# A change to a kernel

A Trainium2 kernel in raw Bass. Each change is traced through the code before it is run; then its result is given, and at the end why.

## The inputs

From the reference program:

~~~python
kernel_name = 'mk_perceiver_d1_seqx_r4_7ed362'
~~~

The reference program's inputs, by name, type and shape:

~~~text
x: float32 [1, 256, 512]
ctx_2048: float32 [1, 4096, 512]
mask_BxSx4224_bf0: bool [1, 256, 1056]
L0_xattn_wq: float32 [512, 512]
L0_xattn_wk: float32 [512, 512]
L0_xattn_wv: float32 [512, 512]
L0_xattn_wo: float32 [512, 512]
L0_attn_Wqa: float32 [512, 192]
L0_attn_g_qa: float32 [192]
L0_attn_Wqb: float32 [192, 3072]
L0_attn_Wkva: float32 [512, 192]
L0_attn_g_kva: float32 [128]
L0_attn_Wkvb: float32 [128, 4096]
L0_attn_Wo: float32 [2048, 512]
L0_ffn_router_w: float32 [512, 32]
L0_ffn_router_bias: float32 [32]
L0_ffn_w_gate: float32 [32, 512, 256]
L0_ffn_w_up: float32 [32, 512, 256]
L0_ffn_w_down: float32 [32, 256, 512]
L0_ffn_sw_gate: float32 [512, 512]
L0_ffn_sw_up: float32 [512, 512]
L0_ffn_sw_down: float32 [512, 512]
~~~

## The kernel

This version passes the check below. Parts that the changes do not touch are left out, as marked.

~~~python
from contextlib import ExitStack
import numpy as np
import concourse.bass as bass
from concourse import mybir
F32 = mybir.dt.float32
F32R = mybir.dt.float32r
ALU = mybir.AluOpType
ACT = mybir.ActivationFunctionType
AX = mybir.AxisListType.X
P = 128
T = 256
D = 512
# ... lines 13 to 16 left out
HEADS, NOPE, ROPE, VDIM = 16, 128, 64, 128
Q_RANK, KV_RANK = 192, 128
QB = Q_RANK - P
PAIRS = HEADS // 2
E, GROUPS, TOP_GROUPS, TOP, I = 32, 8, 4, 8, 256
# ... lines 22 to 25 left out
LN_EPS, RMS_EPS = 1e-5, 1e-6
XSCALE = 1.0 / float(np.sqrt(D))
MSCALE = float(NOPE + ROPE) ** -0.5
MASKED = -1e30
TAKEN = -3e38
T_WQ, T_WK, T_CT, T_WV, T_CN, T_WO, T_QKV, T_M = 0, 1, 2, 10, 11, 19, 20, 21
T_E = T_M + PAIRS
# ... lines 33 to 36 left out
M_SIZES = (896, 1024)
E_SIZES = (1280, 1024, 768)
C_MASK, C_COS, C_SIN, C_RW, C_BIAS, C_GQ, C_GKV, C_TIE = 0, 256, 512, 768, 896, 960, 1152, 1280
C_END = C_TIE + 2 * GROUPS * GROUPS
# ... lines 41 to 53 left out
class Tile:
    def __init__(self, j, s):
        self.slot = s % 2
        self.loaded = (j + (s // 2 + 1)) * 16
        self.number = j * 2 + s
    def split(self, k):
        return self.number + 1 if k < 2 else self.number + (1 - T_E)
    def free(self, k):
        return self.number - 1 if k < 2 else self.number + (-1 - T_E)
def perceiver_layer(nc, x, small, wq, wk, wv, wo, ctx_t, ctx_n, w_qkv, w_rope, w_mla, w_exp, out):
    with ExitStack() as ctx:
        def sb(name, shape, dt=F32):
# ... lines 66 to 72 left out
        smalls = sb("smalls", [P, C_END])
# ... lines 74 to 107 left out
            if len(shape) == 1:
                return v
            return v.rearrange(f"p ({' '.join(names)}) -> p {' '.join(names)}",
                               **dict(zip(names[1:], shape[1:])))
        q_hi, q_lo = op(0, NC, T), op(1024, NC, T)
        k_hi, k_lo = op(2048, NC, T), op(3072, NC, T)
        v_hi, v_lo = op(4096, 2, D), op(5120, 2, D)
        pt_hi, pt_lo = op(6144, 2, 2, 512), op(8192, 2, 2, 512)
        ot_hi, ot_lo = op(0, NC, T), op(1024, NC, T)
        qc_hi, qc_lo = op(2048, 2, T), op(2560, 2, T)
        ckr_hi, ckr_lo = op(3072, 2, T), op(3840, 2, T)
        kvc_hi, kvc_lo = ckr_hi[:, 0, :], ckr_lo[:, 0, :]
        kr_hi, kr_lo = ckr_hi[:, 1, :], ckr_lo[:, 1, :]
        mqk_hi, mqk_lo = op(4608, 2, 2, T), op(5632, 2, 2, T)
        mq_hi, mq_lo = mqk_hi[:, :, 0, :], mqk_lo[:, :, 0, :]
        mk_hi, mk_lo = mqk_hi[:, :, 1, :], mqk_lo[:, :, 1, :]
        mv_hi, mv_lo = op(7168, 2, 2, T), op(8192, 2, 2, T)
        mpt_hi, mpt_lo = op(9216, 2, 512), op(10240, 2, 512)
        qr_hi, qr_lo = mpt_hi[:, :, 384:512], mpt_lo[:, :, 384:512]
        mo_hi, mo_lo = op(6656, 2, T), op(11264, 2, T)
        h_hi, h_lo = op(0, 2, 512), op(1024, 2, 512)
# ... lines 129 to 135 stand in the diff
        kr_cos, kr_sin = (row(256, ROPE), row(1984, ROPE)), (row(320, ROPE), row(2048, ROPE))
        kr_row = row(384, 256).rearrange("p (h n) -> p h n", h=2)
        pair_probs = row(2176, 768).rearrange("p (h n) -> p h n", h=2)
        last_probs = row(2176, 256), row(2432, 512)
        last_pt_hi, last_pt_lo = (op(9216, 256), op(9472, 512)), (op(10240, 256), op(10496, 512))
        q_raw = scores[:, 1, 0:2048].rearrange("p (h n) -> p h n", h=2)
        q_cos = scores[:, 1, 2048:2304].rearrange("p (h n) -> p h n", h=2)
        q_sin = scores[:, 1, 2304:2560].rearrange("p (h n) -> p h n", h=2)
        q_rope = row(3456, 256).rearrange("p (h n) -> p h n", h=2)
        gate_act = scores[:, 1, 0:1024].rearrange("p (r n) -> p r n", r=2)
        h_row = scores[:, 1, 1024:2048].rearrange("p (r n) -> p r n", r=2)
        score_t = scores[0:E, 1, 3200:3200 + T]
        def route(at, n):
            return scores[:, 1, 2048 + at:2048 + at + n]
        x_loaded = [sem(f"x_loaded{h}") for h in range(2)]
        wq_loaded = [sem(f"wq_loaded{k}") for k in range(2)]
        wq_hi_split = sem("wq_hi_split")
        wq_lo_split = sem("wq_lo_split")
        small_loaded = sem("small_loaded")
        loaded_a = [sem(f"loaded_a{s}") for s in range(2)]
        loaded_b = [sem(f"loaded_b{s}") for s in range(2)]
        hi_split = [sem(f"hi_split{k}") for k in range(3)]
        lo_split = [sem(f"lo_split{k}") for k in range(3)]
# ... lines 159 to 176 left out
        kr_part = sem("kr_part")
        kr_done = sem("kr_done")
# ... lines 179 to 188 left out
        qkv_scaled = sem("qkv_scaled")
# ... lines 190 to 206 left out
        def split_lo(eng, t, k, sizes):
            eng.wait_ge(hi_split[k], t.split(k))
            at, n = OFF[k], sizes[k]
            eng.tensor_tensor(w_lo[:, t.slot, at:at + n], raw[:, t.slot, at:at + n],
                              w_hi[:, t.slot, at:at + n].bitcast(F32), ALU.subtract) \
               .then_inc(lo_split[k], 1)
# ... lines 213 to 217 left out
        def wq_lo(dve, c):
# ... lines 219 to 223 left out
            dve.tensor_tensor(w_lo[:, 0, at:at + 512], raw[:, 0, at:at + 512],
                              w_hi[:, 0, at:at + 512].bitcast(F32), ALU.subtract) \
               .then_inc(lo_split[k] if c % 2 else wq_lo_split, 1)
# ... lines 227 to 239 left out
        def half_hi(act, b, full, hi, h, n, rows=slice(0, P), at=0):
            act.wait_ge(bank_full[b], full)
            to, result = chunks(hi, b, h, rows, at, n)
            act.activation(to, result, ACT.Copy).then_inc(ev_hi, 1)
        def half_lo(dve, b, number, hi, lo, h, n, rows=slice(0, P), at=0):
            dve.wait_ge(ev_hi, number)
            to, result = chunks(lo, b, h, rows, at, n)
            dve.tensor_tensor(to, result, hi[rows, at:at + n, half(h)].bitcast(F32), ALU.subtract) \
               .then_inc(ev_lo, 1)
        def tokens_hi(act, b, full, hi, h):
            for k in range(2):
                half_hi(act, b + k, full, hi, h, 2, at=2 * k)
        def tokens_lo(dve, b, number, hi, lo, h):
            for k in range(2):
                half_lo(dve, b + k, number + k, hi, lo, h, 2, at=2 * k)
        def by_head(v):
            return v.rearrange("p h (d a n) -> p h d a n", d=2, a=2)
        def turn_queries(eng, pair, parts):
            at = pair * P
            cos, sin = (smalls[:, c:c + 2 * P].rearrange("p (h n) -> p h n", h=2) for c in (C_COS, C_SIN))
            eng.tensor_tensor(q_cos, q_raw[:, :, at:at + P], cos, ALU.mult).then_inc(rope_part, 1)
            for a in range(2):
                eng.tensor_tensor(by_head(q_sin)[:, :, :, a, :], by_head(q_raw[:, :, at:at + P])[:, :, :, 1 - a, :],
# ... lines 263 to 268 stand in the diff
            def load(t, src, sizes, first=False):
                for part, k, at, n in ((loaded_a, 0, 0, sizes[0]), (loaded_b, 1, sizes[0], sum(sizes[1:]))):
                    if not first:
                        sp.wait_ge(lo_split[k], t.free(k))
                    sp.dma_start(raw[:, t.slot, OFF[k]:OFF[k] + n], src[:, at:at + n]).then_inc(part[t.slot], 16)
            for h, (at, n) in enumerate(((0, D + P), (D + P, D))):
                sp.dma_start(first_rows[:, at:at + n], x[:, at:at + n]).then_inc(x_loaded[h], 16)
            for c in range(NC):
                at = OFF[c // 2] + (c % 2) * 512
                part = (loaded_b if c // 2 else loaded_a)[0] if c % 2 else wq_loaded[c // 2]
                sp.dma_start(raw[:, 0, at:at + 512], wq[:, c * 512:c * 512 + 512]).then_inc(part, 16)
            load(Tile(0, T_WK), wk, X_SIZES, first=True)
            sp.dma_start(smalls[:, :], small[:, :]).then_inc(small_loaded, 16)
            sp.dma_start(rope_raw, w_rope[:, :, :]).then_inc(rope_w_loaded, 16)
            with sp.Fori(0, NG // 2) as j:
                for s in range(2):
                    load(Tile(j, T_CT + s), ctx_t[bass.ds(j * 2 + s, 1)].squeeze(0), X_SIZES)
            load(Tile(0, T_WV), wv, X_SIZES)
            with sp.Fori(0, NG // 2) as j:
                for s in range(2):
                    load(Tile(j, T_CN + s), ctx_n[bass.ds(j * 2 + s, 1)].squeeze(0), X_SIZES)
            load(Tile(0, T_WO), wo, X_SIZES)
            load(Tile(0, T_QKV), w_qkv, Q_SIZES)
            with sp.Fori(0, PAIRS // 2) as j:
                for s in range(2):
                    load(Tile(j, T_M + s), w_mla[bass.ds(j * 2 + s, 1)].squeeze(0), M_SIZES)
# ... lines 295 to 304 left out
        def _(pe):
# ... lines 306 to 315 left out
            def ready(t, k):
                pe.wait_ge(lo_split[k], t.split(k))
# ... lines 318 to 330 left out
            def project_t(t, first_bank, told=None, split=None):
                for m in range(NC):
                    b = first_bank + m // 2
                    for c in range(NC):
                        if m == 0 and c % 2 == 0:
                            ready(t, c // 2)
                            if split is not None:
                                pe.wait_ge(ev_lo, split + c // 2)
# ... lines 339 to 345 left out
            def project_rows(t, a_hi, a_lo, first_bank, width=512, told=None, split=None, midway=(None, None)):
                for h in range(2):
                    for c in range(NC):
                        if split is not None and c % 2 == 0:
                            pe.wait_ge(ev_lo, split + 2 * h + c // 2)
# ... lines 351 to 361 left out
            def zeros(b, stop):
                pe.matmul(bank[b][:, :].rearrange("p (a b) -> p a b", a=4), zero_r[:, :],
                          zero_r[:, :].unsqueeze(1).broadcast_to([P, 4, P]), start=True, stop=stop)
# ... lines 365 to 462 left out
            project_rows(Tile(0, T_WO), ot_hi, ot_lo, 4, told=used[1], split=V_OT,
# ... lines 464 to 471 left out
            def transpose_kv(h):
                pe.wait_ge(rows_ready, h + 1)
                pe.transpose(bank[5 + h][:, 0:P], kvc_row[:, h, :], ident)
                ins = pe.transpose(bank[5 + h][:, P:2 * P], kr_row[:, h, :], ident)
                ins.then_inc(bank_full[5 + h], 1)
            def qkv_half(h, midway):
                t = Tile(0, T_QKV)
# ... lines 479 to 490 left out
            transpose_half(xn, 0, 0, xn_ready, 3, told=used[1])
            qkv_half(0, midway=lambda: transpose_half(xn, 1, 4, xn_ready, 4))
            qkv_half(1, midway=lambda: transpose_q(0))
            def turned(h, g):
                return h if g else 2 + h
            def rope_queries(h, g, told=None):
                product(bank[turned(h, g)][:, :], (qc_hi[:, 0, half(h)], qc_lo[:, 0, half(h)]),
                        (rope_w[:, 0, g, :], rope_w[:, 1, g, :]), True, False, told)
            def rope_queries_rest(g):
                for k, (a, b) in enumerate(((qc_hi, 0), (qc_hi, 1), (qc_lo, 0))):
                    for h in range(2):
                        ins = pe.matmul(bank[turned(h, g)][:, :], a[rest(h), 1, half(h)], rope_w[rest(h), b, 2 + g, :],
                                        start=False, stop=k == 2)
                        if k == 2:
                            ins.then_inc(bank_full[turned(h, g)], 1)
            pe.wait_ge(rope_w_lo, 2)
            pe.wait_ge(ev_lo, V_C)
            pe.wait_ge(qkv_scaled, 1)
            rope_queries(0, 0, told=used[1])
            transpose_q(1)
            rope_queries(0, 1)
# ... lines 512 to 518 stand in the diff
            def queries(t, hd, start):
                added(qk(hd)[:, 0:T], wcols(t, hd * P, P), (qc_hi[:, 0, :], qc_lo[:, 0, :]), start, False)
            def queries_rest(t, starts):
                for k, (a, b) in enumerate(((w_hi, qc_hi), (w_hi, qc_lo), (w_lo, qc_hi))):
                    for hd in range(2):
                        pe.matmul(qk(hd)[:, 0:T], a[rest(hd), t.slot, 256:384], b[rest(hd), 1, :],
                                  start=starts[hd] and k == 0, stop=False, skip_group_check=True)
            def keys(t, hd):
                added(qk(hd)[:, T:2 * T], wcols(t, 384 + hd * P, P), (kvc_hi, kvc_lo), False, True) \
                    .then_inc(bank_full[4 + 3 * hd], 1)
            def values_project(t):
                for h in range(2):
                    ins = product(bank[6][:, h * T:h * T + T], (kvc_hi[:, half(h)], kvc_lo[:, half(h)]),
                                  wcols(t, 640, T), True, True)
                ins.then_inc(bank_full[6], 1)
            def rope_scores(told=None):
                for h, at, n in ((1, 0, T), (0, T, P)):
                    for a, b in ((qr_hi, kr_hi), (qr_hi, kr_lo), (qr_lo, kr_hi)):
                        for hd in range(2):
                            rows = slice(hd * ROPE, hd * ROPE + ROPE)
                            ins = pe.matmul(bank[2 + hd][:, at:at + n], a[rows, h, :], b[rows, 0:n],
                                            start=h == 1 and a is qr_hi and b is kr_hi, stop=False,
# ... lines 541 to 567 left out
                ready(t, 1)
                for h in halves:
                    for hd in heads:
                        ins = product(bank[h][:, :], (mo_hi[:, hd, half(h)], mo_lo[:, hd, half(h)]),
                                      wcols(t, OFF[1] + hd * 512, 512), first and hd == 0, last and hd == 1)
                    if last:
                        ins.then_inc(bank_full[h], 1)
                if not last and 1 in halves and 1 in heads:
                    ins.then_inc(used[1], 1)
            def pair_step(j, s, first_out=False):
                n = j * (2 * PER_PAIR) + (V_MLA + s * PER_PAIR - 1)
                start = isinstance(j, int) and s == 0
                t, last_out = Tile(j, T_M + s + 1), Tile(j, T_M + s - 1)
                pe.wait_ge(ev_lo, n - 2)
                rope_scores(told=used[0] if start else None)
                if not start:
                    ready(t, 0)
                    queries_rest(t, (True, True))
                latent_scores(0)
                if start:
                    pe.wait_ge(ev_lo, n - 1)
                latent_scores(1)
# ... lines 590 to 596 stand in the diff
                    queries(t, hd, False)
                    keys(t, hd)
                pe.wait_ge(ev_lo, n if start else n - 1)
                values_project(t)
                normed, rope = j * 8 + 4 * s, j * 2 + (s + 2)
                transpose_head(0, normed, rope, told=used[0])
                if not start:
# ... lines 604 to 615 stand in the diff
            pe.wait_ge(ev_lo, V_C + 3)
            for hd in range(2):
                keys(t, hd)
            values_project(t)
            pe.wait_ge(rope_ready, 1)
            for h in range(2):
                ins = pe.transpose(bank[5][:, half(h)], q_rope[:, h, :], ident)
            ins.then_inc(bank_full[5], 1)
            rope_queries(1, 1)
            pe.wait_ge(q_raw_ready, 2)
            pair_step(0, 0)
            pe.wait_ge(q_raw_ready, 4)
            pair_step(0, 1, first_out=True)
            with pe.Fori(0, 2) as j:
                pair_step(j, 2)
                pair_step(j, 3)
            pair_step(0, 6)
            n = V_MLA + (PAIRS - 1) * PER_PAIR
            last = Tile(0, T_M + PAIRS - 1)
            ring = (PAIRS - 1) % 2
            def score_last():
                def to(hd, h):
                    n = (h + 1) * P
                    return bank[2 + h][:, hd * n:hd * n + n]
                def latent(hd, h, start, stop):
                    n = (h + 1) * P
                    return added(to(hd, h), (mq_hi[:, hd, half(h)], mq_lo[:, hd, half(h)]),
# ... lines 643 to 645 left out
                for d in range(2):
                    for a, b in ((qr_hi, kr_hi), (qr_hi, kr_lo), (qr_lo, kr_hi)):
                        for hd in range(2):
                            h = hd ^ d
                            rows = slice(hd * ROPE, hd * ROPE + ROPE)
                            ins = pe.matmul(to(hd, h), a[rows, h, :], b[rows, 0:(h + 1) * P], start=False,
# ... lines 652 to 676 left out
            out_pair(Tile(0, T_M + PAIRS - 2), halves=(0,))
            transpose_last(0)
            out_pair(Tile(0, T_M + PAIRS - 2), halves=(1,), heads=(0,))
            pe.wait_ge(ev_lo, n)
            values_last(0)
            out_pair(Tile(0, T_M + PAIRS - 2), halves=(1,), heads=(1,))
# ... lines 683 to 689 left out
            def expert_rows(s, h, b, told=None, split=None, midway=None):
                t = Tile(0, T_E + s)
                for u in range(2):
                    if u == 1 and midway is not None:
                        midway()
                    for c in range(NC):
# ... lines 696 to 698 left out
                        if split is not None and u == 0 and c % 2 == 0:
                            pe.wait_ge(ev_lo, split + c // 2)
# ... lines 701 to 714 left out
            expert_rows(0, 0, 4, split=V_LN3)
            expert_rows(1, 0, 5, midway=lambda: transpose_half(xn, 1, 0, xn_ready, 6))
            expert_rows(0, 1, 6, split=V_LN3 + 2)
# ... lines 718 to 797 left out
        def _(act):
# ... lines 799 to 813 left out
            act.copy(flat(rw_hi[:, :, :]), smalls[:, C_RW:C_RW + NC * E]).then_inc(consts_rounded, 1)
# ... lines 815 to 850 left out
                    for k in range(2):
                        split_hi(act, Tile(j, T_CN + s + 1), k, X_SIZES)
            probs_hi(1, F23["pt_odd"] + 3)
            for s in (NG - 1, NG):
                for k in range(2):
                    split_hi(act, Tile(0, T_CN + s), k, X_SIZES)
            tokens_hi(act, 0, F01["ot"], ot_hi, 0)
            for k in range(2):
                split_hi(act, Tile(0, T_QKV), k, Q_SIZES)
            tokens_hi(act, 2, F23["ot"], ot_hi, 1)
            split_hi(act, Tile(0, T_M), 0, M_SIZES)
            tokens_hi(act, 0, F01["ln2"], xt_hi, 0)
            split_hi(act, Tile(0, T_M), 1, M_SIZES)
            tokens_hi(act, 4, F45["ln2"], xt_hi, 1)
            def compressed_q_hi(h):
                half_hi(act, 4 + 3 * h, (F67 if h else F45)["c"], qc_hi, h, 2)
            def compressed_kv_hi(h):
                half_hi(act, 5 + h, (F67 if h else F45)["c"], ckr_hi, h, 2)
            def rope_rows(h, g):
                b = h if g else 2 + h
                act.wait_ge(bank_full[b], (F01 if g else F23)["rope"])
                act.copy(q_raw[:, h, g * 512:g * 512 + 512], bank[b][:, :]).then_inc(q_raw_ready, 1)
# ... lines 873 to 880 stand in the diff
                out_hi(act, 4 + 3 * hd, j * 2 + ((F7 if hd else F4)["qk"] + s), flat(mqk_hi[:, hd, :, :]), 512)
            def pair_v_hi(j, s):
                out_hi(act, 6, j * 2 + (F6["v"] + s), flat(mv_hi[:, s % 2, :, :]), 512)
            def pair_out_hi(j, s):
                out_hi(act, 5, j * 2 + (F5["o"] + s), flat(mo_hi[:, :, :]), 512)
            def head_exps(j, s, hd):
                for i, (h, at, n) in enumerate(((1, 0, T), (0, T, P))):
                    act.wait_ge(m_bias_ready, j * 8 + (4 * s + 2 * hd + i + 1))
                    k = 2 * hd + h
                    p = pair_probs[:, hd, at:at + n]
                    act.activation(p, p, ACT.Exp, bias=m_bias[:, k:k + 1], scale=-1.0,
                                   accum_out=m_sum[:, k:k + 1]).then_inc(m_exp, 1)
            def head_probs_hi(j, s, hd):
                out_hi(act, 2 + hd, j * 4 + (F23["pt"] + 2 * s), mpt_hi[:, hd, :], 512)
            def pair_step(j, s, sizes=M_SIZES):
                head_exps(j, s, 0)
                pair_out_hi(j, s - 1)
                head_exps(j, s, 1)
                for hd in range(2):
                    pair_qk_hi(j, s + 1, hd)
                    head_probs_hi(j, s, hd)
                pair_v_hi(j, s + 1)
                if sizes is not None:
                    split_hi(act, Tile(j, T_M + s + 3), 0, sizes)
                split_hi(act, Tile(j, T_M + s + 1), 1, M_SIZES)
# ... lines 906 to 910 left out
            split_hi(act, Tile(0, T_M + 2), 0, M_SIZES)
# ... lines 912 to 918 left out
            for h in range(2):
                rope_rows(h, 1)
            split_hi(act, Tile(0, T_M + 3), 0, M_SIZES)
            split_hi(act, Tile(0, T_M + 1), 1, M_SIZES)
# ... lines 923 to 987 left out
        def _(dve):
# ... lines 989 to 993 left out
            def norm_stats(h, midway=None):
# ... lines 995 to 998 left out
                dve.tensor_scalar(var_eps[:, h:h + 1], mean_var[:, h, 1:2], LN_EPS, None, ALU.add) \
                   .then_inc(var_ready, 1)
            def normalize(h, roots):
                dve.wait_ge(rstd_ready, roots)
                dve.tensor_scalar(xn[:, h, :], res[:, h, :], mean_var[:, h, 0:1], rstd[:, h:h + 1],
                                  ALU.subtract, ALU.mult).then_inc(xn_ready, 1)
            def add_to_residual(b, full, h, number):
                dve.wait_ge(bank_full[b + h], full)
                dve.tensor_tensor(res[:, h, :], bank[b + h][:, :], res[:, h, :], ALU.add) \
# ... lines 1008 to 1023 left out
            for k in range(2):
                split_lo(dve, Tile(0, T_WK), k, X_SIZES)
            split_pair_lo(V_Q, 2, q_hi, q_lo)
            for k in range(2):
                split_lo(dve, Tile(0, T_CT), k, X_SIZES)
            split_pair_lo(V_K, 4, k_hi, k_lo)
            dve.wait_ge(consts_rounded, 1)
            dve.tensor_tensor(flat(rw_lo[:, :, :]), smalls[:, C_RW:C_RW + NC * E],
# ... lines 1032 to 1036 left out
            with dve.Fori(0, NG // 2) as j:
                for s in range(2):
                    for k in range(2):
                        split_lo(dve, Tile(j, T_CT + s + 1), k, X_SIZES)
# ... lines 1041 to 1051 left out
            dve.tensor_scalar(exp_bias[:, :], neg_max[:, :], XSCALE, None, ALU.mult).then_inc(bias_ready, 1)
            for k in range(2):
                split_lo(dve, Tile(0, T_CN), k, X_SIZES)
# ... lines 1055 to 1061 left out
            with dve.Fori(0, NG // 2 - 1) as j:
                for s in range(2):
                    probs_lo(1 - s, j * 4 + (V_PT + 4 + 2 * s))
                    for k in range(2):
                        split_lo(dve, Tile(j, T_CN + s + 1), k, X_SIZES)
            probs_lo(1, V_PT + 16)
            for s in (NG - 1, NG):
                for k in range(2):
                    split_lo(dve, Tile(0, T_CN + s), k, X_SIZES)
            dve.wait_ge(p_ready, 2 * (NG + 1))
            then(dve.tensor_reduce(row_sum[:, :], sums[:, :, :], AX, ALU.add))
            then(dve.reciprocal(row_inv[:, :], row_sum[:, :]))
            def normalize_output(h):
                dve.wait_ge(bank_full[6 + h], F67["pv"])
                dve.tensor_scalar(o_row[:, h, :], bank[6 + h][:, :], row_inv[:, h:h + 1], None, ALU.mult) \
                   .then_inc(o_ready, 1)
            def center(h):
                then(dve.bn_stats(stat[:, h, :], res[:, h, :]))
                then(dve.bn_aggr(mean_var[:, h, :], stat[:, h, :]))
                dve.tensor_scalar(xn[:, h, :], res[:, h, :], mean_var[:, h, 0:1], None, ALU.subtract) \
                   .then_inc(xn_ready, 1)
                dve.tensor_scalar(var_eps[:, h:h + 1], mean_var[:, h, 1:2], LN_EPS, None, ALU.add) \
                   .then_inc(var_ready, 1)
            def gained_q(h):
                dve.wait_ge(bank_full[2 + h], F23["qkv"])
                both = [P, 2, QB]
                dve.tensor_tensor(qc_row[:, h, 0:P], bank[2 + h][:, 0:P], smalls[:, C_GQ:C_GQ + P],
                                  ALU.mult).then_inc(qc_ready, 1)
                dve.tensor_tensor(qc_row[:, h, P:2 * P].rearrange("p (d n) -> p d n", d=2),
                                  bank[2 + h][:, P:Q_RANK].unsqueeze(1).broadcast_to(both),
                                  smalls[:, C_GQ + P:C_GQ + Q_RANK].unsqueeze(1).broadcast_to(both),
                                  ALU.mult).then_inc(qc_ready, 1)
            def scaled_rows(h):
                dve.wait_ge(rstd_ready, 3 + h)
                dve.tensor_scalar(qkv_row[:, h, :], bank[2 + h][:, 0:384], rstd[:, h:h + 1], None, ALU.mult) \
                   .then_inc(qkv_scaled, 1)
                dve.wait_ge(qkv_scaled, h + 1)
# ... lines 1099 to 1105 stand in the diff
            def kv_rows(h):
                dve.wait_ge(rstd_ready, 5 + h)
                dve.wait_ge(kr_done, h + 1)
                dve.scalar_tensor_tensor(out=kvc_row[:, h, :], in0=qkv_row[:, h, Q_RANK:Q_RANK + KV_RANK],
                                         scalar=rstd[:, 3 + 2 * h:4 + 2 * h], in1=smalls[:, C_GKV:C_GKV + KV_RANK],
                                         op0=ALU.mult, op1=ALU.mult).then_inc(rows_ready, 1)
            def query_scales():
                roots = rstd[:, 2:6].rearrange("p (h k) -> p h k", k=2)[:, :, 0]
                then(dve.tensor_tensor(q_root[:, :], roots, rstd[:, 0:2], ALU.mult))
                dve.tensor_scalar(q_neg[:, :], q_root[:, :], -MSCALE, None, ALU.mult).then_inc(q_scale_ready, 1)
                dve.wait_ge(q_scale_ready, 1)
            def compressed_q_lo(h):
                half_lo(dve, 4 + 3 * h, V_C + h, qc_hi, qc_lo, h, 2)
            def compressed_kv_lo(h):
                half_lo(dve, 5 + h, V_C + 2 + h, ckr_hi, ckr_lo, h, 2)
            normalize_output(0)
            tokens_lo(dve, 0, V_OT, ot_hi, ot_lo, 0)
            normalize_output(1)
            split_lo(dve, Tile(0, T_QKV), 0, Q_SIZES)
            tokens_lo(dve, 2, V_OT + 2, ot_hi, ot_lo, 1)
            split_lo(dve, Tile(0, T_QKV), 1, Q_SIZES)
            add_to_residual(4, F45["wo"], 0, 1)
            center(0)
            add_to_residual(4, F45["wo"], 1, 2)
            tokens_lo(dve, 0, V_LN2, xt_hi, xt_lo, 0)
            center(1)
            tokens_lo(dve, 4, V_LN2 + 2, xt_hi, xt_lo, 1)
            gained_q(0)
# ... lines 1134 to 1152 stand in the diff
                   .then_inc(m_bias_ready, 1)
            def head_bias(j, s, hd):
                dve.wait_ge(bank_full[2 + hd], j * 4 + (F23["scores"] + 2 * s))
                for h, at, n in ((1, 0, T), (0, T, P)):
                    masked_scores(2 + hd, at, n, pair_probs[:, hd, at:at + n], h, 2 * hd + h)
            def head_normalize(j, s, hd):
                dve.wait_ge(m_exp, j * 8 + (4 * s + 2 * hd + 2))
                k = slice(2 * hd, 2 * hd + 2)
                dve.reciprocal(m_inv[:, k], m_sum[:, k]).then_inc(m_inv_ready, 1)
                dve.wait_ge(m_inv_ready, j * 4 + (2 * s + hd + 1))
                for h, at, n in ((1, 0, T), (0, T, P)):
                    v = pair_probs[:, hd, at:at + n]
                    dve.tensor_scalar(v, v, m_inv[:, 2 * hd + h:2 * hd + h + 1], None, ALU.mult).then_inc(m_norm, 1)
            def pair_out_lo(n):
                out_lo(dve, 5, n, flat(mo_hi[:, :, :]), flat(mo_lo[:, :, :]), 512)
            def head_qk_lo(n, hd):
                out_lo(dve, 4 + 3 * hd, n, flat(mqk_hi[:, hd, :, :]), flat(mqk_lo[:, hd, :, :]), 512)
            def head_probs_lo(n, hd):
                out_lo(dve, 2 + hd, n, mpt_hi[:, hd, :], mpt_lo[:, hd, :], 512)
            def pair_v_lo(n, s):
                out_lo(dve, 6, n, flat(mv_hi[:, s % 2, :, :]), flat(mv_lo[:, s % 2, :, :]), 512)
            def pair_step(j, s, sizes=M_SIZES):
                n = j * (2 * PER_PAIR) + (V_MLA + s * PER_PAIR - 1)
                for hd in range(2):
                    head_bias(j, s, hd)
                split_lo(dve, Tile(j, T_M + s), 1, M_SIZES)
                head_normalize(j, s, 0)
                pair_out_lo(n)
                head_normalize(j, s, 1)
                for hd in range(2):
                    head_qk_lo(n + 1 + 2 * hd, hd)
                    head_probs_lo(n + 2 + 2 * hd, hd)
                pair_v_lo(n + 5, s + 1)
                if sizes is not None:
                    split_lo(dve, Tile(j, T_M + s + 3), 0, sizes)
            head_qk_lo(V_M0, 0)
            dve.wait_ge(ev_hi, V_M0 + 1)
# ... lines 1190 to 1195 stand in the diff
            for hd in range(2):
                head_normalize(0, 0, hd)
            for hd in range(2):
# ... lines 1199 to 1209 stand in the diff
            pair_step(0, PAIRS - 2, sizes=None)
            split_lo(dve, Tile(0, T_M + PAIRS - 1), 1, M_SIZES)
            def last_bias(h):
                dve.wait_ge(bank_full[2 + h], F23["scores"] + 2 * (PAIRS - 1))
                n = (h + 1) * P
                for hd in range(2):
                    masked_scores(2 + h, hd * n, n, last_probs[h][:, hd * n:hd * n + n], h, 2 * h + hd)
            def last_normalize(h):
                dve.wait_ge(m_exp, 4 * (PAIRS - 1) + 2 * (h + 1))
                k = slice(2 * h, 2 * h + 2)
                dve.reciprocal(m_inv[:, k], m_sum[:, k]).then_inc(m_inv_ready, 1)
                dve.wait_ge(m_inv_ready, 2 * (PAIRS - 1) + h + 1)
                n = (h + 1) * P
                for hd in range(2):
                    v = last_probs[h][:, hd * n:hd * n + n]
                    dve.tensor_scalar(v, v, m_inv[:, 2 * h + hd:2 * h + hd + 1], None, ALU.mult) \
                       .then_inc(m_norm, 1)
            def last_probs_lo(h):
                out_lo(dve, 2 + h, n + 2 * h, last_pt_hi[h], last_pt_lo[h], 256 * (h + 1))
            n = V_MLA + (PAIRS - 1) * PER_PAIR
            pair_out_lo(n - 1)
# ... lines 1231 to 1236 left out
            split_lo(dve, Tile(0, T_E), 2, E_SIZES)
# ... lines 1238 to 1245 left out
            split_lo(dve, Tile(0, T_E + 1), 0, E_SIZES)
            normalize(1, 8)
            split_lo(dve, Tile(0, T_E + 1), 2, E_SIZES)
            tokens_lo(dve, 0, V_LN3 + 2, xt_hi, xt_lo, 1)
            split_lo(dve, Tile(0, T_E), 1, E_SIZES)
            def rows_hidden(s, h):
                dve.wait_ge(row_silu, 2 * h + s + 1)
                b = 4 + 2 * h + s
                dve.tensor_tensor(h_row[:, s, h * I:h * I + I], bank[b][:, I:2 * I], gate_act[:, s, h * I:h * I + I],
                                  ALU.mult).then_inc(row_hidden, 1)
# ... lines 1256 to 1258 left out
            split_lo(dve, Tile(0, T_E + 1), 1, E_SIZES)
            rows_hidden(0, 1)
            split_lo(dve, Tile(0, T_E + 2), 0, E_SIZES)
            rows_hidden(1, 1)
            out_lo(dve, 0, V_H, h_hi[:, 0, :], h_lo[:, 0, :], 512)
            split_lo(dve, Tile(0, T_E + 2), 2, E_SIZES)
# ... lines 1265 to 1277 left out
            def expert_add(j, s):
                for h in range(2):
# ... lines 1280 to 1284 left out
                    dve.scalar_tensor_tensor(out=res[:, h, :], in0=bank[b][:, :], scalar=w, in1=res[:, h, :],
                                             op0=ALU.mult, op1=ALU.add).then_inc(res_done, 1)
            def expert_product(j, s):
# ... lines 1288 to 1290 left out
                dve.tensor_tensor(h_row[:, s % 2, :], bank[up][:, :], gate_act[:, s % 2, :], ALU.mult) \
# ... lines 1292 to 1301 left out
            for k in (0, 2):
                split_lo(dve, Tile(0, T_E + 3), k, E_SIZES)
            split_lo(dve, Tile(0, T_E + 2), 1, E_SIZES)
            expert_add(0, 0)
            dve.wait_ge(score_taken, 1)
            then(dve.tensor_tensor(choice, score, smalls[:, C_BIAS:C_BIAS + 64], ALU.add))
# ... lines 1308 to 1315 left out
            then(dve.tensor_tensor(g_two[:, 32:48], g_top[:, 0:16], g_two[:, 16:32], ALU.add))
# ... lines 1317 to 1319 left out
            other = by_half.unsqueeze(2).broadcast_to(cube)
            own = by_half.unsqueeze(3).broadcast_to(cube)
            def cubed(v):
                return v.rearrange("p (h i k) -> p h i k", h=2, i=GROUPS)
            then(dve.tensor_tensor(cubed(beats), other, own, ALU.is_gt))
            then(dve.tensor_tensor(cubed(ties), other, own, ALU.is_equal))
            then(dve.tensor_tensor(ties, ties, smalls[:, C_TIE:C_TIE + 128], ALU.mult))
            then(dve.tensor_tensor(beats, beats, ties, ALU.add))
            then(dve.tensor_reduce(rank, beats.rearrange("p (g k) -> p g k", k=GROUPS), AX, ALU.add))
            then(dve.tensor_scalar(chosen_g, rank, float(TOP_GROUPS), None, ALU.is_lt))
            then(dve.tensor_tensor(masked.rearrange("p (g n) -> p g n", n=PER),
                                   choice.rearrange("p (g n) -> p g n", n=PER),
                                   chosen_g.unsqueeze(2).broadcast_to([P, 2 * GROUPS, PER]), ALU.mult))
            then(dve.tensor_scalar(masked, masked, 0.0, None, ALU.add))
# ... lines 1334 to 1338 left out
            then(dve.tensor_tensor(picked, picked, score, ALU.mult))
            then(dve.tensor_reduce(total, picked.rearrange("p (h n) -> p h n", h=2), AX, ALU.add))
            then(dve.reciprocal(scaled, total))
            for h in range(2):
                then(dve.tensor_scalar(weights[:, h, SHARED:NE], picked[:, h * E:h * E + E], scaled[:, h:h + 1],
                                       ROUTED_SCALE, ALU.mult, ALU.mult))
            def expert_splits(j, s):
                split_lo(dve, Tile(j, T_E + s + 1), 1, E_SIZES)
                for k in (0, 2):
                    split_lo(dve, Tile(j, T_E + s + 2), k, E_SIZES)
            def last_add():
                s = NE - 1
                for h, b, full, at, n in ((0, 6, F6["moe"] + s // 2, 0, 512), (1, 7, F7["moe"] + s // 2, 0, 256),
# ... lines 1352 to 1354 left out
                    dve.scalar_tensor_tensor(out=res[:, h, at:at + n], in0=bank[b][:, 0:n], scalar=weights[:, h, s:s + 1],
                                             in1=res[:, h, at:at + n], op0=ALU.mult, op1=ALU.add).then_inc(res_done, 1)
# ... lines 1357 to 1359 left out
            expert_add(1, 0)
            expert_hidden(1, 1)
            expert_splits(1, 1)
            expert_add(1, 1)
            with dve.Fori(2, NE // 2 - 1) as j:
                for s in range(2):
                    expert_hidden(j, s)
                    expert_splits(j, s)
                    expert_add(j, s)
            expert_hidden(0, NE - 2)
            split_lo(dve, Tile(0, T_E + NE - 1), 1, E_SIZES)
            expert_hidden(0, NE - 1)
            expert_add(0, NE - 2)
            last_add()
        @block.gpsimd
        def _(pool):
            def root(n, at, cols):
                pool.wait_ge(var_ready, n)
                pool.tensor_tensor(rstd[:, at:at + cols], var_eps[:, at:at + cols], power[:, at:at + cols],
                                   ALU.pow).then_inc(rstd_ready, 1)
            pool.memset(zero_r.bitcast(F32)[:, :], 0.0).then_inc(zeroed, 1)
            pool.memset(power[:, :], -0.5).then_inc(power_set, 1)
# ... lines 1382 to 1410 stand in the diff
                if pair == 1:
                    pool.wait_ge(bank_full[5], F5["rope_t"])
                else:
                    pool.wait_ge(bank_full[3], F23["pt"] + 2 * (pair - 2))
                turn_queries(pool, pair, 3 * pair)
            for h in range(2):
                root(7 + h, h, 1)
def _rope_tables():
    half = np.arange(0, ROPE, 2, dtype=np.float32) / np.float32(ROPE)
    inv = (np.float32(1.0) / np.power(np.float32(10000.0), half)).astype(np.float32)
    ang = np.arange(T, dtype=np.float32)[:, None] * inv[None, :]
    ang = np.concatenate([ang, ang], axis=-1).astype(np.float32)
    sign = np.where(np.arange(ROPE) < ROPE // 2, np.float32(-1), np.float32(1))
    return np.cos(ang), np.sin(ang) * sign
def _chunked(w):
    return np.ascontiguousarray(w.reshape(NC, P, -1).transpose(1, 0, 2).reshape(P, -1))
def kernel(**inputs):
    import concourse.bacc as _bacc
    from concourse.bass_utils import run_bass_kernel_spmd as _run
    a = {k: np.asarray(v) for k, v in inputs.items()}
    rows = np.zeros((P, 2, D + P), np.float32)
    rows[:, :, 0:D] = a["x"][0].reshape(2, P, D).transpose(1, 0, 2)
# ... lines 1433 to 1435 left out
    cos, sin = _rope_tables()
    for at, table in ((C_COS, cos), (C_SIN, sin)):
# ... lines 1438 to 1441 left out
    small[:, C_GQ:C_GQ + Q_RANK] = a["L0_attn_g_qa"][None, :]
    small[:, C_GKV:C_GKV + KV_RANK] = a["L0_attn_g_kva"][None, :]
# ... lines 1444 to 1449 left out
    wqb = a["L0_attn_Wqb"].reshape(Q_RANK, PAIRS, 2, NOPE + ROPE)
    wkvb = a["L0_attn_Wkvb"].reshape(KV_RANK, PAIRS, 2, NOPE + VDIM)
    wout = a["L0_attn_Wo"].reshape(PAIRS, 2, VDIM, D)
    w_mla = np.zeros((PAIRS, P, sum(M_SIZES)), np.float32)
# ... lines 1454 to 1460 left out
    turned = wqb[:, :, :, NOPE:].reshape(Q_RANK, 2, 512)
# ... lines 1462 to 1464 left out
    def halves(w, axis):
        return np.stack(np.split(w, 2, axis=axis))
# ... lines 1467 to 1485 left out
~~~

## The check

Each version is built for the chip and then run in the instruction-level simulator with its race detector on. The run must end, and the outputs must be finite and agree with the reference within bounds. A version can fail by a data race, a semaphore race, a deadlock, NaN or inf, wrong values, a read of memory that it has not written, or a refusal by the build. The simulator fills memory that was never written with NaN and refuses most reads of bytes that still belong to an earlier tile.

## Change 1, to the kernel above

~~~diff
--- before.py
+++ after.py
@@ -129,7 +129,7 @@
         scores = sb("scores", [P, 2, KEYS])
         def row(at, n):
             return scores[:, 0, at:at + n]
-        squares = row(1664, 320)
+        squares = row(1664, 320), row(2944, 320)
         qkv_row = row(2176, 768).rearrange("p (h n) -> p h n", h=2)
         qc_row = row(640, 512).rearrange("p (h n) -> p h n", h=2)
         kvc_row = row(1408, 256).rearrange("p (h n) -> p h n", h=2)
@@ -263,6 +263,21 @@
                                   by_head(sin)[:, :, :, a, :], ALU.mult).then_inc(rope_part, 1)
             eng.wait_ge(rope_part, parts + 3)
             eng.tensor_tensor(q_rope, q_cos, q_sin, ALU.add).then_inc(rope_ready, 1)
+        R2 = ROPE // 2
+        def rope_keys(eng, h):
+            eng.wait_ge(qkv_scaled, h + 1)
+            raw_k = qkv_row[:, h, Q_RANK + KV_RANK:384]
+            cos, sin = (smalls[:, at + h * P:at + h * P + ROPE] for at in (C_COS, C_SIN))
+            eng.tensor_tensor(kr_cos[h], raw_k, cos, ALU.mult).then_inc(kr_part, 1)
+            for a in range(2):
+                to, other = a * R2, (1 - a) * R2
+                eng.tensor_tensor(kr_sin[h][:, to:to + R2], raw_k[:, other:other + R2], sin[:, to:to + R2], ALU.mult) \
+                   .then_inc(kr_part, 1)
+            eng.wait_ge(kr_part, 3 * h + 3)
+            both = [P, 2, ROPE]
+            eng.tensor_tensor(kr_row[:, h, :].rearrange("p (d n) -> p d n", d=2),
+                              kr_cos[h].unsqueeze(1).broadcast_to(both), kr_sin[h].unsqueeze(1).broadcast_to(both),
+                              ALU.add).then_inc(kr_done, 1)
         block = ctx.enter_context(nc.Block())
         @block.sync
         def _(sp):
@@ -512,7 +527,6 @@
             pe.wait_ge(ev_lo, V_C + 1)
             pe.wait_ge(qkv_scaled, 2)
             rope_queries(1, 0)
-            transpose_kv(0)
             rope_queries_rest(0)
             def qk(hd):
                 return bank[4 + 3 * hd]
@@ -590,7 +604,6 @@
                 if start:
                     ready(t, 0)
                     queries_rest(t, (True, True))
-                    rope_queries_rest(1)
                 else:
                     values_pair((s - 1) % 2)
                 for hd in range(2):
@@ -604,12 +617,15 @@
                     pe.wait_ge(ev_lo, n)
                     out_pair(last_out, first=first_out, halves=(0,), heads=(0,))
                 transpose_head(1, normed, rope)
-                if not start:
+                if start:
+                    rope_queries_rest(1)
+                else:
                     out_pair(last_out, first=first_out, halves=(0,), heads=(1,))
                     out_pair(last_out, first=first_out, halves=(1,))
             t = Tile(0, T_M)
             ready(t, 0)
             queries_rest(t, (True, True))
+            transpose_kv(0)
             queries(t, 0, False)
             transpose_kv(1)
             queries(t, 1, False)
@@ -873,8 +889,8 @@
             compressed_q_hi(0)
             split_hi(act, Tile(0, T_M + 1), 0, M_SIZES)
             compressed_q_hi(1)
+            rope_rows(0, 0)
             compressed_kv_hi(0)
-            rope_rows(0, 0)
             compressed_kv_hi(1)
             rope_rows(1, 0)
             def pair_qk_hi(j, s, hd):
@@ -1099,7 +1115,7 @@
             def mean_square(h, k):
                 at, n = ((0, Q_RANK), (Q_RANK, KV_RANK))[k]
                 v = qkv_row[:, h, at:at + n]
-                ins = dve.tensor_tensor_reduce(squares[:, k * Q_RANK:k * Q_RANK + n], v, v, 1.0 / n, RMS_EPS, ALU.mult,
+                ins = dve.tensor_tensor_reduce(squares[h][:, k * Q_RANK:k * Q_RANK + n], v, v, 1.0 / n, RMS_EPS, ALU.mult,
                                                ALU.add, var_eps[:, 2 + 2 * h + k:3 + 2 * h + k])
                 if k == 1:
                     ins.then_inc(var_ready, 1)
@@ -1134,19 +1150,19 @@
             scaled_rows(0)
             mean_square(0, 0)
             compressed_q_lo(0)
-            mean_square(0, 1)
             gained_q(1)
             scaled_rows(1)
+            mean_square(0, 1)
             compressed_q_lo(1)
-            kv_rows(0)
             mean_square(1, 0)
             mean_square(1, 1)
+            kv_rows(0)
+            rope_keys(dve, 1)
+            kv_rows(1)
             compressed_kv_lo(0)
-            kv_rows(1)
             compressed_kv_lo(1)
             dve.wait_ge(q_raw_ready, 2)
             turn_queries(dve, 0, 0)
-            query_scales()
             def masked_scores(b, at, n, to, h, k):
                 dve.tensor_tensor_reduce(to, bank[b][:, at:at + n], smalls[:, C_MASK + T - n:C_MASK + T],
                                          q_neg[:, h:h + 1], -TAKEN, ALU.add, ALU.min, m_bias[:, k:k + 1]) \
@@ -1190,6 +1206,9 @@
             dve.tensor_tensor(qr_lo, bank[5][:, 0:T].rearrange("p (h n) -> p h n", h=2), qr_hi.bitcast(F32),
                               ALU.subtract).then_inc(ev_lo, 1)
             head_qk_lo(V_M0 + 2, 1)
+            query_scales()
+            dve.wait_ge(lo_split[0], Tile(0, T_M).split(0))
+            split_lo(dve, Tile(0, T_M + 1), 0, M_SIZES)
             for hd in range(2):
                 head_bias(0, 0, hd)
             pair_v_lo(V_M0 + 3, 0)
@@ -1199,11 +1218,10 @@
                 head_qk_lo(V_MLA + hd, hd)
             for hd in range(2):
                 head_probs_lo(V_MLA + 2 + hd, hd)
-            dve.wait_ge(lo_split[0], Tile(0, T_M + 1).split(0))
             split_lo(dve, Tile(0, T_M + 2), 0, M_SIZES)
             pair_v_lo(V_MLA + 4, 1)
-            split_lo(dve, Tile(0, T_M), 1, M_SIZES)
             split_lo(dve, Tile(0, T_M + 3), 0, M_SIZES)
+            dve.wait_ge(lo_split[1], Tile(0, T_M).split(1))
             for i in range(1, PAIRS - 3):
                 pair_step(0, i)
             pair_step(0, PAIRS - 3, sizes=E_SIZES)
@@ -1382,29 +1400,15 @@
             pool.wait_ge(power_set, 1)
             for h in range(2):
                 root(h + 1, h, 1)
-            R2 = ROPE // 2
-            def rope_keys(h):
-                pool.wait_ge(qkv_scaled, h + 1)
-                raw_k = qkv_row[:, h, Q_RANK + KV_RANK:384]
-                cos, sin = (smalls[:, at + h * P:at + h * P + ROPE] for at in (C_COS, C_SIN))
-                pool.tensor_tensor(kr_cos[h], raw_k, cos, ALU.mult).then_inc(kr_part, 1)
-                for a in range(2):
-                    to, other = a * R2, (1 - a) * R2
-                    pool.tensor_tensor(kr_sin[h][:, to:to + R2], raw_k[:, other:other + R2], sin[:, to:to + R2], ALU.mult) \
-                       .then_inc(kr_part, 1)
-                pool.wait_ge(kr_part, 3 * h + 3)
-                both = [P, 2, ROPE]
-                pool.tensor_tensor(kr_row[:, h, :].rearrange("p (d n) -> p d n", d=2),
-                                  kr_cos[h].unsqueeze(1).broadcast_to(both), kr_sin[h].unsqueeze(1).broadcast_to(both),
-                                  ALU.add).then_inc(kr_done, 1)
             pool.wait_ge(lo_split[0], Tile(0, T_QKV).split(0))
             split_lo(pool, Tile(0, T_M), 0, M_SIZES)
             for h in range(2):
                 root(3 + h, h, 1)
-            for h in range(2):
-                rope_keys(h)
+            pool.wait_ge(lo_split[1], Tile(0, T_QKV).split(1))
+            split_lo(pool, Tile(0, T_M), 1, M_SIZES)
+            rope_keys(pool, 0)
+            for h in range(2):
                 root(5 + h, 2 + 2 * h, 2)
-            split_lo(pool, Tile(0, T_M + 1), 0, M_SIZES)
             for pair in range(1, PAIRS):
                 if pair == PAIRS // 2:
                     pool.wait_ge(q_raw_ready, 4)
~~~

### Trace

1. Hunks in order.
- `squares` becomes `row(1664, 320), row(2944, 320)`, in `scores` half 0.
- `rope_keys(eng, h)` moves out of the pool block. It touches `kr_cos`, `kr_sin`, `kr_row`, `kr_part`, `kr_done`.
- PE: `transpose_kv(0)` (bank 5) moves after `queries_rest(t, ...)` of tile `T_M`.
- PE: `rope_queries_rest(1)` (banks 0, 1) moves to the end of the starting `pair_step`.
- ACT: `rope_rows(0, 0)` (bank 2) goes ahead of `compressed_kv_hi(0)` (bank 5).
- DVE: `mean_square` writes `squares[h]`. The norm sequence is reordered, `rope_keys(dve, 1)` is added, and `query_scales()` moves later.
- DVE takes the part 0 lo split of `T_M + 1`. It gives up part 1 of `T_M` and gains a wait on `lo_split[1]`.
- Pool takes part 1 of `T_M`, keeps `rope_keys` for h = 0 only, and does both roots afterwards.

2. Layout. `squares[0]` covers 1664 to 1984 and `squares[1]` covers 2944 to 3264. `qkv_row` and `pair_probs` cover 2176 to 2944, `q_rope` covers 3456 to 3712, and `kr_cos[1]`/`kr_sin[1]` cover 1984 to 2112. No overlap. `q_rope` already reaches 3712, so 3264 is in bounds. With k = 1, n = 128, the slice is 192:320 of 320. The older contents were attention scores. These writes follow the Wo projection and `center`, as those to 1664 do. The two h values no longer share scratch.

3. Can the waits on `kr_part` be met by the wrong engine? Pool makes increments 1 to 3 and waits for 3; DVE makes 4 to 6 and waits for 6. If DVE started early, its three could satisfy pool's wait. But DVE runs `kv_rows(0)` first, whose `dve.wait_ge(kr_done, h + 1)` waits for 1. Only pool's final add for h = 0 can bring that, and it comes after pool's `wait_ge(kr_part, 3)`. The counts are ordered. `kr_done` becomes 1 by pool and 2 by DVE, and `kv_rows(1)` waits for 2. That same-engine wait is needed, since the Trainium skill's VectorE page says the DRAIN does not make a same-engine read-after-write safe, only where DVE reads what it wrote; here nothing in DVE reads `kr_row`.

4. PE's reads of `kr_row`. `transpose_kv(h)` waits `rows_ready >= h + 1`, incremented by `kv_rows(h)`, itself after `kr_done >= h + 1`. So kr_row[0] from pool and kr_row[1] from DVE are both covered. `rope_keys` on DVE has all operands in SBUF at partition 0, which is legal.

5. The norm counts. `var_ready` is 2 after the first norm and 4 after both `center` calls. `mean_square(0, 1)` gives 5 and `mean_square(1, 1)` gives 6. Pool: `root(3)`, `root(4)`, `rope_keys(pool, 0)`, `root(5, 2, 2)`, `root(6, 4, 2)`. `kv_rows(0)` waits `rstd_ready >= 5` and `kv_rows(1)` waits 6. Does pool wait on something DVE does only afterwards? `rope_keys(pool, 0)` needs `qkv_scaled >= 1`, and both `scaled_rows` and both `mean_square(., 1)` now precede `kv_rows(0)`. No cycle. `scaled_rows(1)` needs `rstd_ready >= 4`, which pool makes before its new split.

6. Pool's new split. `Tile(0, T_M)` is number 21, slot 1. `lo_split[1]` is 21 after T_QKV and pool waits for that, then makes 22. It needs `hi_split[1] >= 22` from ACT's `split_hi(act, Tile(0, T_M), 1, M_SIZES)`. That sits after `tokens_hi(act, 0, F01["ln2"], xt_hi, 0)`, reached from `xn_ready` 3 without any result of pool's later roots. SP loads the part when `lo_split[1] >= 20`, which is T_WO's. Is `w_lo` slot 1 still being read for T_WO? The ln2 transposes follow the Wo matmuls in PE order, and ACT has waited for their bank; matmuls complete in program order. The hi split, and so pool's write, comes later.

7. DVE's next increment of `lo_split[1]` is 23, in `pair_step(0, 1)`, after `dve.wait_ge(lo_split[1], Tile(0, T_M).split(1))`, so after 22. SP's load of T_M+2 part 1 waits for 22 and still follows the read of slot 1. These counts are monotone and ordered.

8. `lo_split[0]`: T_QKV 21 by DVE, T_M 22 by pool after its wait, T_M+1 23 by DVE after `dve.wait_ge(lo_split[0], Tile(0, T_M).split(0))`, then 24 and 25 by DVE. The removed wait for 23 named an increment now made by the same engine. Does the later split of T_M+1 block PE? `ready(t, 0)` for it stands after `latent_scores(1)`. DVE's split comes before `head_bias` and needs pool's part 0 split of T_M, through the wait ahead of it, and ACT's `split_hi` of T_M+1, issued before `compressed_q_hi(1)`. SP's load of T_M+3 part 0 waits for 23, which arrives without needing that load. No cycle.

9. The kv transposes. PE now runs `rope_queries(1, 0)`, `rope_queries_rest(0)`, `queries_rest` of T_M, `transpose_kv(0)`. ACT now waits for bank 2 ("rope") before bank 5 ("c"), the same order as PE. With the old ACT order no issue would exist either, since neither PE step waits for ACT's copy of the other. DVE reaches `kv_rows(1)` before `compressed_kv_lo(0)`, so `rows_ready` 2 does not depend on ACT's `compressed_kv_hi`. `ev_hi` order remains q0, q1, kv0, kv1, since `rope_rows` increments `q_raw_ready`.

10. Banks 4 and 7 are overwritten by `queries_rest` with start True. Their DVE readers `compressed_q_lo(0)` and `(1)` are V_C and V_C + 1, and PE has waited for V_C + 1. Does the bank 5 transpose damage the open groups? The Trainium skill's PSUM page says clearing covers only the output's bank, and 5 is neither 4 nor 7. Bank 5 is reused for `q_rope` after `pe.wait_ge(ev_lo, V_C + 3)`.

11. `rope_queries_rest(1)` accumulates into banks 0 and 1, opened by `rope_queries(0, 1)` and `rope_queries(1, 1)`. Between them the starting step writes scores and probabilities in banks 2 and 3, qk in 4 and 7, and values in 6. `out_pair` is skipped at start. The first `out_pair` into banks 0 and 1 follows `pe.wait_ge(q_raw_ready, 4)`. Could ACT stall PE? PE needs `m_norm` from pair 0 for its transposes. ACT's `rope_rows(h, 1)` is printed after lines 912 to 918, left out, which by the counts hold pair 0's exps and copies. Where `rope_w` lies is also left out.

12. DVE's T_M+3 part 0 split waits for ACT after `rope_rows(h, 1)`, which waits for the moved PE matmuls. PE's transposes need `head_normalize(0, 0, hd)`, which DVE has already issued. It closes.

13. `query_scales()` now runs before the first `head_bias`, the only reader of `q_neg`. It reads `rstd[:, 0:6]` after `kv_rows(1)` waited for 6. Pool rewrites columns 0 and 1 only at `root(7 + h)`, behind much later `var_ready` counts. `head_bias` overwrites `qkv_row` through `pair_probs`, and pool's read of it ended before `kr_done` 1.

14. Weighing. No fault follows from the printed lines. The riskiest access is the shared `kr_part` between pool and DVE, closed by `dve.wait_ge(kr_done, h + 1)` in `kv_rows(0)` ahead of `rope_keys(dve, 1)`. What remains is the unseen ACT order and the placement of `rope_w`. The forecast is a pass.

Verdict before the run: it passes the check (chance of passing: 87 in 100).

### Result

The version passed the check. It also gave the right result on a Trainium2 chip.

## Why change 1 passed

A near version failed with a data race:

~~~text
RaceCondition: Single-core race (core 0)
WRITE(scores) without proper synchronization with prior op WRITE(scores) which is DVE instruction #135, but this WRITE is only synchronized with DVE instructions through #134.
Prior Instruction I-2863 : DVE TENSOR_TENSOR_REDUCE wait:S[qkv_scaled]>=2 out=[dt.float32@scores_set+1856:[[8704, 128], [1, 128]], dt.float32@var_eps_set+3:[[6, 128], [1, 1]]] in=[dt.float32@scores_set+2368:[[8704, 128], [1, 128]], dt.float32@scores_set+2368:[[8704, 128], [1, 128]], 0.000001, 0.0078125] isa_opcode=174 verify=True op_name=TENSOR_TENSOR_REDUCE rd1_en=True subdim=0 shape=CustomDveShape.TTSS imm2=0.0 row=1 perf_max=0 stateful=False 
[cut]
~~~

From that version to this one:

~~~diff
--- before.py
+++ after.py
@@ -130,5 +130,5 @@
         def row(at, n):
             return scores[:, 0, at:at + n]
-        squares = row(1664, 320)
+        squares = row(1664, 320), row(2944, 320)
         qkv_row = row(2176, 768).rearrange("p (h n) -> p h n", h=2)
         qc_row = row(640, 512).rearrange("p (h n) -> p h n", h=2)
@@ -1116,5 +1116,5 @@
                 at, n = ((0, Q_RANK), (Q_RANK, KV_RANK))[k]
                 v = qkv_row[:, h, at:at + n]
-                ins = dve.tensor_tensor_reduce(squares[:, k * Q_RANK:k * Q_RANK + n], v, v, 1.0 / n, RMS_EPS, ALU.mult,
+                ins = dve.tensor_tensor_reduce(squares[h][:, k * Q_RANK:k * Q_RANK + n], v, v, 1.0 / n, RMS_EPS, ALU.mult,
                                                ALU.add, var_eps[:, 2 + 2 * h + k:3 + 2 * h + k])
                 if k == 1:
~~~

The easy place to break is the scratch output of `mean_square`. Before the change, waits that covered the first call stood between `mean_square(0, 1)` and `mean_square(1, 1)`. One was in `scaled_rows(1)`, which waits on its own `qkv_scaled` increment. Another was `dve.wait_ge(rstd_ready, 5 + h)` in `kv_rows(0)`, which reached back to the first call through `var_ready` and pool's root.

The change moves `kv_rows(0)` after both calls. `mean_square(0, 1)` now follows `scaled_rows(1)`, so the wait on `qkv_scaled` does not cover it, and no later wait covers it before `mean_square(1, 1)`.

In the near version both calls write 1664 + 192 = 1856 onward, 128 wide. The message prints `scores_set+1856`, input 2368 = 2176 + 192 and `var_eps_set+3`, which is h = 0, k = 1. The later WRITE is cut; it is likely `mean_square(1, 1)`. DVE #135 is not covered by synchronization through #134.

`squares = row(1664, 320), row(2944, 320)` with `squares[h]` moves the second call to 2944 + 192 = 3136. The k = 0 pair stays ordered in any case, because `scaled_rows(1)` waits on its own increment after `mean_square(0, 0)`.

The deciding rule, from the message, is that DVE queue order alone does not order two overlapping writes. Whether the near version harms a chip is not run.

The trace in hindsight. Step 2 holds the deciding fact, "no longer share scratch", but never says that moving `kv_rows(0)` and `mean_square(0, 1)` left no wait between the two calls that covers the first, which made the separate scratch necessary unless a wait or an explicit drain was added. Step 14 instead ranks `kr_part` as riskiest.

Step 3, "That same-engine wait is needed, since", cites a DVE read-after-write; DVE does not read `kr_row`. PE reads it behind `rows_ready`, which `kv_rows(1)` increments on a DVE instruction issued after that add, so the wait is not needed here.

Step 13, "It reads `rstd[:, 0:6]`": the columns read are 0, 1, 2 and 4. Also "`head_bias`, the only reader of `q_neg`": `last_bias` reads it too through `masked_scores`.

Steps 11 and 12 rested on left-out lines; the pass settles their doubts about ACT order and the placement of `rope_w` for this version. Step 9's claim about the old ACT order is not run.

To carry over. When a reordering moves a waiting call from between two writes of the same scratch on VectorE, check whether any remaining wait covers the first write, even if the scratch is only a by-product output. If none does, check that the two outputs are disjoint.
